# Filler matmuls on the tensor engine inside every turn of the edge loop, written to part of the spare PSUM bank

A Trainium2 kernel in raw Bass, reviewed for correctness before it was run.

## The reference

~~~python
import numpy as np
import jax
import jax.numpy as jnp
def _softmax(x, axis=-1):
    return jax.nn.softmax(x, axis=axis)
def _gelu(x):
    return jax.nn.gelu(x, approximate=True)
def _silu(x):
    return jax.nn.silu(x)
def _sigmoid(x):
    return jax.nn.sigmoid(x)
def _layernorm(x, axis=-1, eps=1e-05):
    m = jnp.mean(x, axis=axis, keepdims=True)
    v = jnp.var(x, axis=axis, keepdims=True)
    return (x - m) / jnp.sqrt(v + eps)
def _scatter_add(tgt, idx, src, axis=0):
    return tgt.at[idx].add(src)
def _segment_sum(src, seg, n):
    return jax.ops.segment_sum(src, seg, n)
kernel_name = 'mk_gnn_resnorm_d1_gnn_r8_36cd62'
def setup_inputs(seed: int=0):
    np.random.seed(seed)
    _w = jnp.asarray
    def _rec_inputs():
        import jax
        import jax.numpy as jnp
        _gk = jax.random.key(seed)
        x = -0.000202 + 1 * jax.random.normal(jax.random.fold_in(_gk, 1), (12500, 128), jnp.float32)
        _s = jax.random.randint(jax.random.fold_in(_gk, 2), (100000,), 0, 12500, jnp.int32)
        _d = jax.random.randint(jax.random.fold_in(_gk, 3), (100000,), 0, 12500, jnp.int32)
        _loop = jnp.arange(12500, dtype=jnp.int32)
        src = jnp.concatenate([_s, _d, _loop])
        dst = jnp.concatenate([_d, _s, _loop])
        _o = jnp.argsort(dst, stable=True)
        src = src[_o]
        dst = dst[_o]
        edge_attr_128 = -4.21973e-05 + 0.999841 * jax.random.normal(jax.random.fold_in(_gk, 11), (212500, 128), jnp.float32)
        return (x, src, dst, edge_attr_128)
    x, src, dst, edge_attr_128 = _rec_inputs()
    def _L0_gnn_setup():
        import jax, jax.numpy as jnp
        import numpy as np
        NUM_HEADS = 8
        BN_EPS = 1e-05
        ATTN_EPS = 1e-06
        key = jax.random.key(seed)
        N, E, D = (6250, 75000, 128)
        ks = jax.random.split(key, 7)
        s = 1.0 / np.sqrt(D).astype(np.float32)
        return {'x': jax.random.normal(ks[0], (N, D), jnp.float32), 'edge_attr': jax.random.normal(ks[1], (E, D), jnp.float32), 'WQ': jax.random.normal(ks[2], (D, D), jnp.float32) * s, 'WK': jax.random.normal(ks[3], (D, D), jnp.float32) * s, 'WV': jax.random.normal(ks[4], (D, D), jnp.float32) * s, 'WE': jax.random.normal(ks[5], (D, D), jnp.float32) * s, 'bn_gamma': jnp.ones((D,), jnp.float32), 'bn_beta': jnp.zeros((D,), jnp.float32), 'edge_index': jax.random.randint(ks[6], (2, E), 0, N, dtype=jnp.int32)}
    _L0_gnn_all = _L0_gnn_setup()
    _L0_gnn_in = {k: v for k, v in _L0_gnn_all.items() if k in ('WQ', 'WK', 'WV', 'WE', 'bn_gamma', 'bn_beta')}
    del _L0_gnn_all
    return {'x': x, 'src': src, 'dst': dst, 'edge_attr_128': edge_attr_128, 'L0_gnn_WQ': _L0_gnn_in['WQ'], 'L0_gnn_WK': _L0_gnn_in['WK'], 'L0_gnn_WV': _L0_gnn_in['WV'], 'L0_gnn_WE': _L0_gnn_in['WE'], 'L0_gnn_bn_gamma': _L0_gnn_in['bn_gamma'], 'L0_gnn_bn_beta': _L0_gnn_in['bn_beta']}
def reference(x, src, dst, edge_attr_128, L0_gnn_WQ, L0_gnn_WK, L0_gnn_WV, L0_gnn_WE, L0_gnn_bn_gamma, L0_gnn_bn_beta):
    import jax
    import jax.numpy as jnp
    def _L0_gnn_ref(x, edge_attr, WQ, WK, WV, WE, bn_gamma, bn_beta, edge_index):
        import jax, jax.numpy as jnp
        import numpy as np
        NUM_HEADS = 8
        BN_EPS = 1e-05
        ATTN_EPS = 1e-06
        N, D = x.shape
        H = NUM_HEADS
        dh = D // H
        Q = (x @ WQ).reshape(N, H, dh)
        K = (x @ WK).reshape(N, H, dh)
        V = (x @ WV).reshape(N, H, dh)
        Eh = (edge_attr @ WE).reshape(-1, H, dh)
        src, dst = (edge_index[0], edge_index[1])
        score = K[src] * Q[dst] / jnp.sqrt(jnp.float32(dh)) * Eh
        score = jnp.exp(jnp.clip(score.sum(-1, keepdims=True), -5.0, 5.0))
        msg = V[src] * score
        wV = jax.ops.segment_sum(msg, dst, num_segments=N)
        Z = jax.ops.segment_sum(score, dst, num_segments=N)
        h_attn = (wV / (Z + ATTN_EPS)).reshape(N, D)
        h = x + h_attn
        mean = h.mean(axis=0)
        var = jnp.mean((h - mean) ** 2, axis=0)
        return (h - mean) * jax.lax.rsqrt(var + BN_EPS) * bn_gamma + bn_beta
    edge_index = jnp.stack([src, dst])
    x = _layernorm(x + _L0_gnn_ref(x, edge_attr_128, L0_gnn_WQ, L0_gnn_WK, L0_gnn_WV, L0_gnn_WE, L0_gnn_bn_gamma, L0_gnn_bn_beta, edge_index), axis=-1)
    return x
_drawn_inputs = setup_inputs
def setup_inputs(seed=0):
    import zlib
    import numpy as np
    out = dict(_drawn_inputs(seed))
    spreads = {'L0_gnn_bn_gamma': (1.0, 0.2), 'L0_gnn_bn_beta': (0.0, 0.1)}
    factors = {}
    for name, (base, spread) in spreads.items():
        noise = np.random.default_rng([zlib.crc32(name.encode()), seed]).standard_normal(out[name].shape)
        drawn = base * np.exp(spread * noise) if base else spread * noise
        out[name] = jnp.asarray(drawn.astype(out[name].dtype))
    for name, factor in factors.items():
        out[name] = (out[name] * factor).astype(out[name].dtype)
    return out
~~~

## The kernel before

This version passed the check below.

Parts that the change does not touch are left out, as marked.

~~~python
P = 128
HEADS = 8
TILES = 4
EG = P * TILES
WIN = 42
PARTS = 3
ROWS = WIN * PARTS
SLOTS = 16
EARS = 8
QUAD = 4
HEAD = 1
LIFT = 12
SOON = 32
RAWS = 2
IDLE = {13: 18, 14: 6, 15: 16}
TURNED = {13: 3, 14: 5, 15: 8}
PACE = (2, 3, 5, 7, 8, 10, 12, 15, 17, 19)
NB = 512
BLK = 480
LAG = 5
SHIFT = 8
REACH = 640
HALF = 128
FAR = -(1 << 20)
E_REAL = 212500
BN_EPS = 1e-5
ATTN_EPS = 1e-6
LN_EPS = 1e-5
def build(nc, x, xT, src, dst, dst_rows, first, first_tiles, edgeT, wq, wk, wv, we, gamma, beta, out):
    from contextlib import ExitStack
    import concourse.bass as bass
    from concourse import mybir
    F32, I32, BF16 = mybir.dt.float32, mybir.dt.int32, mybir.dt.bfloat16
    ALU = mybir.AluOpType
    ACT = mybir.ActivationFunctionType
    AX = mybir.AxisListType
    ds = bass.ds
    N, D = out.shape
    NX = xT.shape[1]
    NG = edgeT.shape[0] * QUAD
    NT = NG * TILES
    E = E_REAL
    DH = D // HEADS
    KV = 2 * D
    TURNS = NG // SLOTS
    LAST_TILES = -(-(E - (NG - 1) * EG) // P)
    CHUNKS = -(-N // NB)
    SWEEP = -(-N // (2 * HALF))
    NPAD = SWEEP * 2 * HALF
    LASTB = N - (TURNS - 1) * BLK
    MOST = LASTB // TILES
    ZW = BLK + REACH + WIN
    PIECE = TILES * KV
    ROOM0 = SLOTS - LIFT
    PIECES = -(-N // PIECE)
    LOADS = [(0, 512), (512, 1024), (1024, 2048), (2048, 4096), (4096, 6144), (6144, 8192), (8192, 10240), (10240, N)]
    assert D == P and SLOTS % EARS == 0 and EARS % QUAD == 0 and NG % SLOTS == 0 and ROWS <= P and NT == src.shape[1] and LASTB <= NB and (N - (CHUNKS - 1) * NB) % TILES == 0
    assert REACH + WIN <= 2 * BLK and NX == (TURNS + 1) * BLK and 0 < PIECES - LIFT < ROOM0 - 1 and LASTB % TILES == 0
    with ExitStack() as ctx:
        def sb(name, shape, dt=F32):
            return ctx.enter_context(nc.sbuf_tensor(name, shape, dt))
        def bank(name):
            return ctx.enter_context(nc.psum_tensor(name, [P, 512], F32))
        def sem(name):
            return ctx.enter_context(nc.semaphore(name))
        kv_rows = nc.dram_tensor("kv_rows", (N, KV), F32).ap()
        q_rows = nc.dram_tensor("q_rows", (NX, PARTS * D), BF16).ap()
        q_parts = q_rows.rearrange("n (k d) -> (n k) d", k=PARTS)
        rel_rows = nc.dram_tensor("rel_rows", (NG, EG), BF16).ap()
        z_far = nc.dram_tensor("z_far", (HEADS, N), F32).ap()
        spare_ps = bank("spare_ps")
        qe_ps = [bank(f"qe_ps{b}") for b in range(2)]
        eh_ps = [bank(f"eh_ps{b}") for b in range(2)]
        agg_ps = [bank(f"agg_ps{b}") for b in range(2)]
        aux_ps = bank("aux_ps")
        ZROWS = TILES * HEADS
        msg_ps = [agg_ps[b][:, 0:WIN] for b in range(2)]
        z_ps = [agg_ps[b][0:ZROWS, 64:64 + TILES * WIN] for b in range(2)]
        zT_ps = aux_ps[:, BLK:BLK + TILES * HEADS]
        places_ps = [agg_ps[b][:, 256:256 + WIN] for b in range(2)]
        zero_ps = spare_ps[0:ZROWS, 0:TILES]
        in_ps = agg_ps[0][0:1, 320:321]
        score_ps = [qe_ps[b][:, 0:TILES * HEADS] for b in range(2)]
        proj_ps = [agg_ps, qe_ps, eh_ps]
        q_ps = [aux_ps, spare_ps]
        yT_ps = [spare_ps] + qe_ps + eh_ps + agg_ps + [aux_ps]
        acc = sb("acc", [P, NPAD])
        ring = sb("ring", [P, SLOTS * PIECE])
        kv = ring[:, :].rearrange("p (s j d) -> p s j d", s=SLOTS, j=TILES)
        ea = sb("ea", [P, EARS, EG])
        src_t = sb("src_t", [P, NT], I32)
        rel_t = sb("rel_t", [P, NT])
        dst_t = rel_t[:, :].bitcast(I32)
        first_t = sb("first_t", [P, NG], I32)
        ident = sb("ident", [P, P])
        centre = sb("centre", [P, P])
        ones = sb("ones", [P, 1])
        iota = sb("iota", [P, HALF])
        iota_i = sb("iota_i", [P, HALF], I32)
        minus_w = sb("minus_w", [P, 1])
        sel0 = sb("sel0", [ZROWS + HEADS, HEADS])
        w_kv = sb("w_kv", [P, KV])
        w_q = sb("w_q", [P, D])
        we_sb = sb("we_sb", [P, D])
        gam = sb("gam", [P, 1])
        bet = sb("bet", [P, 1])
        eps_attn = sb("eps_attn", [P, 1])
        eps_bn = sb("eps_bn", [P, 1])
        eps_ln = sb("eps_ln", [P, 1])
        inside = sb("inside", [P, 1])
        stray_i = sb("stray_i", [1, 1], I32)
        q_win = sb("q_win", [ROWS, EARS, D], BF16)
        rel_wide = sb("rel_wide", [P, EARS // QUAD, QUAD * EG], BF16)
        ohT = sb("ohT", [ROWS, 4, EG], BF16)
        onehot = sb("onehot", [P, 8, TILES, WIN])
        kq = sb("kq", [P, TILES, D])
        ssum = sb("ssum", [P, TILES * HEADS])
        sclip = sb("sclip", [P, 2, TILES * HEADS])
        score = sb("score", [P, 4, TILES * HEADS])
        xq = sb("xq", [P, BLK])
        q_st = sb("q_st", [P, 2, TILES, PARTS, D], BF16)
        q_rest = sb("q_rest", [P, TILES, D])
        z_live = sb("z_live", [P, TILES, ZW])
        xs = sb("xs", [P, NB])
        z_eps = sb("z_eps", [P, TILES * HEADS])
        z_rec = sb("z_rec", [P, TILES * HEADS])
        z_wide = sb("z_wide", [P, TILES * HEADS, DH])
        hstat = sb("hstat", [P, TURNS, 6])
        bn = sb("bn", [P, 8])
        ysq = sb("ysq", [P, 2, 2 * TILES])
        ystd = sb("ystd", [P, 2, 2 * TILES])
        yrec = sb("yrec", [P, 2, 2 * TILES])
        xT_early = acc
        low, both = (ea[:, k:k + 4, :].rearrange("p s e -> p (s e)")[:, 0:NT] for k in (0, 4))
        ZP = 80
        zeros = ea[0:ZP, 0:3, :].rearrange("p s e -> p (s e)")[:, 0:HEADS * N // ZP]
        base_i = ring[:, (SLOTS - 1) * PIECE:(SLOTS - 1) * PIECE + NG + SLOTS].bitcast(I32)
        hi_i = ring[:, (SLOTS - 2) * PIECE:(SLOTS - 2) * PIECE + NG].bitcast(I32)
        mid_i = ring[:, (SLOTS - 2) * PIECE + NG:(SLOTS - 2) * PIECE + 2 * NG].bitcast(I32)
        KVB = 8
        TP = NT // P
        dst_r = z_live[:, :, :].rearrange("p c n -> p (c n)")[:, 0:NT].bitcast(I32)
        rel_r = rel_wide[:, :, :].rearrange("p s e -> p (s e)")[:, 0:NT]
        first_r, low_r, high_r, mid_r = (sb(f"{k}_r", [P, TP], I32) for k in ("first", "low", "high", "mid"))
        turn_r, lag_r, end_r = (sb(f"{k}_r", [P, TP]) for k in ("turn", "lag", "end"))
        steps_i = xq[:, BLK - WIN:BLK].bitcast(I32)
        steps = xq[:, BLK - 2 * WIN:BLK - WIN]
        tile_i = xq[:, 0:TP * TURNS].bitcast(I32)
        raw = sb("raw", [P, RAWS, EG])
        more_raw = onehot[:, :, :, :].rearrange("p s j w -> p (s j w)")[:, 0:(KVB - ROOM0 - RAWS) * EG].rearrange("p (s e) -> p s e", e=EG)
        lift_x = [xs[:, :], z_wide[:, :, :].rearrange("p q d -> p (q d)")]
        lift_t = [spare_ps, aux_ps]
        lift_ps = [qe_ps, eh_ps]
        x_low = ring[:, ROOM0 * PIECE:SLOTS * PIECE]
        x_high = ring[:, 0:(PIECES - LIFT) * PIECE]
        y_one = ea[:, 0:4, :]
        y_sum = ea[:, 4:8, :]
        y_sq = [z_wide[:, :, :].rearrange("p q d -> p (q d)"), kq[:, :, :].rearrange("p j d -> p (j d)")]
        BANKS = len(yT_ps)
        PAIRS = TURNS // 2
        o_rows = ring[:, (ROOM0 - 2) * PIECE:ROOM0 * PIECE].rearrange("p (s j d) -> p s j d", s=4, j=TILES)
        ident_zero = sem("ident_zero")
        consts_made = sem("consts_made")
        consts_cast = sem("consts_cast")
        w_landed = sem("w_landed")
        wqe_landed = sem("wqe_landed")
        idx_landed = [sem(f"idx_landed{k}") for k in range(3)]
        ends_landed = sem("ends_landed")
        gb_landed = sem("gb_landed")
        x_landed = [sem(f"x_landed{k}") for k in range(len(LOADS))]
        proj_ready = sem("proj_ready")
        proj_low = sem("proj_low")
        proj_high = sem("proj_high")
        kv_stored = [sem(f"kv_stored{s}") for s in range(KVB)]
        setup_step = sem("setup_step")
        inside_done = sem("inside_done")
        inside_sum = sem("inside_sum")
        stray_known = sem("stray_known")
        acc_clear = sem("acc_clear")
        zeros_made = sem("zeros_made")
        z_zeroed = sem("z_zeroed")
        zps_clear = sem("zps_clear")
        wq_scaled = sem("wq_scaled")
        xq_landed = sem("xq_landed")
        q_ready = sem("q_ready")
        q_hi = sem("q_hi")
        q_rem = sem("q_rem")
        q_mid = sem("q_mid")
        q_lo = sem("q_lo")
        q_stored = sem("q_stored")
        ea_landed = [sem(f"ea_landed{s}") for s in range(EARS // QUAD)]
        win_landed = [sem(f"win_landed{s}") for s in range(EARS)]
        kv_landed = [sem(f"kv_landed{s}") for s in range(SLOTS)]
        lift_turned = sem("lift_turned")
        lift_copied = sem("lift_copied")
        onehot_done = sem("onehot_done")
        rows_landed = sem("rows_landed")
        tile_step = sem("tile_step")
        rel_made = sem("rel_made")
        rel_stored = sem("rel_stored")
        rel_landed = [sem(f"rel_landed{s}") for s in range(EARS // QUAD)]
        ohT_squared = sem("ohT_squared")
        ohT_made = sem("ohT_made")
        qe_ready = sem("qe_ready")
        eh_ready = sem("eh_ready")
        kq_done = sem("kq_done")
        prod_done = sem("prod_done")
        ssum_done = sem("ssum_done")
        clip_done = sem("clip_done")
        exp_done = sem("exp_done")
        score_kept = sem("score_kept")
        msg_done = sem("msg_done")
        agg_ready = sem("agg_ready")
        agg_added = sem("agg_added")
        fin_x = sem("fin_x")
        fin_z = sem("fin_z")
        z_turned = sem("z_turned")
        z_shifted = sem("z_shifted")
        z_moved = sem("z_moved")
        zr_done = sem("zr_done")
        zw_done = sem("zw_done")
        rT_turned = sem("rT_turned")
        att_done = sem("att_done")
        h_done = sem("h_done")
        hstat_done = sem("hstat_done")
        st_begun = sem("st_begun")
        st_cleared = sem("st_cleared")
        st_loaded = sem("st_loaded")
        st_bounded = sem("st_bounded")
        st_gathering = sem("st_gathering")
        st_gathered = sem("st_gathered")
        st_turned = sem("st_turned")
        st_copied = sem("st_copied")
        st_products = sem("st_products")
        st_step = sem("st_step")
        st_clip = sem("st_clip")
        st_exp = sem("st_exp")
        st_keyed = sem("st_keyed")
        st_onehots = sem("st_onehots")
        st_summed = sem("st_summed")
        st_added = sem("st_added")
        st_stored = sem("st_stored")
        st_src, st_dst, st_safe = (sb(f"st_{k}", [P, TILES], I32) for k in ("src", "dst", "safe"))
        st_low, st_in, st_key, st_key_hi = (sb(f"st_{k}", [P, TILES]) for k in ("low", "in", "key", "key_hi"))
        st_ea = ea[:, 0, :]
        st_kv = ea[:, 1:3, :].rearrange("p s e -> p (s e)").rearrange("p (j d) -> p j d", j=TILES)
        st_onehot = ea[:, 3:5, :].rearrange("p s e -> p (s e)").rearrange("p (j d) -> p j d", j=TILES)
        st_x = ea[:, 5, :].rearrange("p (j d) -> p j d", j=TILES)
        st_xT = ea[:, 6, :]
        st_z = ring[0:HEADS, HEAD * PIECE:HEAD * PIECE + NPAD]
        assert HEAD * PIECE + NPAD <= SLOTS * PIECE
        late_landed = [sem(f"late_landed{k}") for k in range(PIECES)]
        bn_step = sem("bn_step")
        bn_std = sem("bn_std")
        y1_done = sem("y1_done")
        y_done = sem("y_done")
# ... lines 257 to 263 left out
        def strays(eng, before, group_body, after, count_of=NG):
            eng.wait_ge(stray_known, 1)
            count = eng.value_load(stray_i[0:1, 0:1], min_val=0, max_val=E)
            with eng.If(count > 0):
                before()
                with eng.Fori(0, count_of) as g:
# ... lines 270 to 280 left out
        def late(lo, hi):
            cut = LIFT * PIECE
            return x_low[:, lo:hi] if hi <= cut else x_high[:, lo - cut:hi - cut]
        def early(n, count):
            return isinstance(n, int) and n < count
        def tiles_of(n):
            return LAST_TILES if isinstance(n, int) and n == NG - 1 else TILES
# ... lines 288 to 308 left out
        def _(sp):
# ... lines 310 to 360 left out
            def load_places(t, u):
                _, s, n = group(t, u)
                half = s // QUAD % (EARS // QUAD)
                if not early(n, EARS):
                    sp.wait_ge(ohT_squared, n - EARS + QUAD)
                four = rel_rows[ds(n, QUAD), :].rearrange("(a g) e -> a (g e)", a=1).to_broadcast([P, QUAD * EG])
                sp.dma_start(rel_wide[:, half, :], four).then_inc(rel_landed[half], 16)
            def load_edges(t, u, quad):
                _, s, n = group(t, u)
                half = s // QUAD % (EARS // QUAD)
                if not early(n, EARS):
                    sp.wait_ge(eh_ready, n - EARS + QUAD)
                four = ea[:, half * QUAD:(half + 1) * QUAD, :].rearrange("p s e -> p (s e)")
                sp.dma_start(four, edgeT[ds(quad, 1), :, :].rearrange("a d e -> (a d) e")).then_inc(ea_landed[half], 16)
            def load_range(t, u):
                _, s, n = group(t, u)
                node = sp.value_load(first_t[0:1, ds(n, 1)], min_val=0, max_val=N - WIN)
                if not early(n, EARS):
                    sp.wait_ge(qe_ready, n - EARS + 1)
                sp.dma_start(q_win[:, s % EARS, :], q_parts[ds(node * PARTS, ROWS), :]).then_inc(win_landed[s % EARS], 16)
# ... lines 381 to 428 left out
        def _(pool):
            nc.gpsimd.memset(ident[:, :], 0.0).then_inc(ident_zero, 1)
            nc.gpsimd.memset(zeros, 0.0).then_inc(zeros_made, 1)
            pool.wait_ge(ident_zero, 1)
            nc.gpsimd.affine_select(out=ident[:, :], in_=ident[:, :], compare_op=ALU.not_equal, fill=1.0, base=0,
                                    pattern=[[-1, P]], channel_multiplier=1).then_inc(consts_made, 1)
            nc.gpsimd.iota(iota_i[:, :], pattern=[[1, HALF]], base=0, channel_multiplier=0).then_inc(consts_made, 1)
# ... lines 436 to 505 left out
        def _(act):
# ... lines 507 to 513 left out
            QP = BLK // TILES
# ... lines 515 to 535 left out
            def place(t, u, k):
                turn, s, n = group(t, u, k)
                half = s // QUAD % (EARS // QUAD)
                if s % QUAD == 0:
                    act.wait_ge(rel_landed[half], 16 * twice(turn, s))
                if not early(n, 4):
                    act.wait_ge(qe_ready, n - 3)
                nc.scalar.activation(ohT[:, s % 4, :], rel_wide[0:ROWS, half, s % QUAD * EG:(s % QUAD + 1) * EG], ACT.Square, bias=minus_w[0:ROWS, :]).then_inc(ohT_squared, 1)
                act.wait_ge(ohT_squared, n + 1)
                nc.scalar.activation(ohT[:, s % 4, :], ohT[:, s % 4, :], ACT.Relu, scale=-1.0, bias=ones[0:ROWS, :]).then_inc(ohT_made, 1)
            def exponent(t, u):
# ... lines 547 to 549 left out
                nc.scalar.activation(score_ps[s % 2][:, 0:sums], sclip[:, s % 2, 0:sums], ACT.Exp).then_inc(exp_done, 1)
                if not early(n, 4):
                    act.wait_ge(agg_ready, n - 3)
                nc.scalar.activation(score[:, s % 4, 0:sums], sclip[:, s % 2, 0:sums], ACT.Exp).then_inc(score_kept, 1)
# ... lines 554 to 632 left out
        def _(pe):
            QP = BLK // TILES
            def project_q(q, rows, size):
                for j in range(TILES):
                    last = pe.matmul(q[0:size // TILES, j * D:(j + 1) * D], rows[:, j:size:TILES], w_q[:, :], start=True, stop=True)
                last.then_inc(q_ready, 1)
            pe.wait_ge(w_landed, 32)
            for c in range(CHUNKS):
                parts = nodes_of(c)
                pe.wait_ge(x_landed[load_of(c)], 16)
                for half in range(2):
                    if c >= 3:
                        pe.wait_ge((proj_low, proj_high)[half], c - 2)
                    for j in (2 * half, 2 * half + 1):
                        rows = xT_early[:, c * NB + j:c * NB + parts * TILES:TILES]
                        last = pe.matmul(proj_ps[c % 3][half][0:parts, (j % 2) * KV:(j % 2 + 1) * KV], rows, w_kv[:, :], start=True, stop=True)
                    last.then_inc(proj_ready, 1)
                if c == 1:
# ... lines 651 to 655 left out
            pe.wait_ge(inside_done, 1)
            pe.wait_ge(q_rem, 2)
            pe.matmul(in_ps, ones[:, :], inside[:, :], start=True, stop=True).then_inc(inside_sum, 1)
            def stray_products(g):
                pe.wait_ge(st_loaded, 48 * (g + 1))
                pe.wait_ge(st_gathered, 16 * 2 * TILES * (g + 1))
                for j in range(TILES):
                    op = pe.transpose(aux_ps[:, j * P:(j + 1) * P], st_x[:, j, :], ident[:, :])
                op.then_inc(st_turned, 1)
                for j in range(TILES):
                    pe.matmul(eh_ps[0][:, j * P:(j + 1) * P], st_ea[:, j * P:(j + 1) * P], we_sb[:, :], start=True, stop=True)
                pe.wait_ge(st_copied, g + 1)
                for j in range(TILES):
                    op = pe.matmul(eh_ps[1][:, j * P:(j + 1) * P], st_xT[:, j * P:(j + 1) * P], w_q[:, :], start=True, stop=True)
                op.then_inc(st_products, 1)
                def sweep(v):
                    pe.wait_ge(st_onehots, g * SWEEP + v + 1)
                    for j in range(TILES):
                        pe.matmul(qe_ps[0][:, 0:2 * HALF], st_kv[:, j, D:KV], st_onehot[:, j, :], start=(j == 0), stop=(j == TILES - 1))
                    for j in range(TILES):
                        op = pe.matmul(qe_ps[1][0:HEADS, 0:2 * HALF], score[:, 0, j * HEADS:(j + 1) * HEADS], st_onehot[:, j, :], start=(j == 0), stop=(j == TILES - 1))
                    op.then_inc(st_summed, 1)
                with pe.Fori(0, SWEEP) as v:
                    sweep(v)
            strays(pe, lambda: None, stray_products, lambda: pe.wait_ge(st_gathered, 16 * TILES * (2 * NG + LIFT)))
            pe.wait_ge(st_begun, 1)
            pe.wait_ge(zps_clear, 4)
            pe.wait_ge(consts_cast, 1)
            pe.wait_ge(wqe_landed, 32)
            pe.sem_inc(z_turned, 1)
            def lift_turn(g):
                pe.wait_ge(kv_landed[room_of(g)], 16 * TILES)
                if g >= 2:
                    pe.wait_ge(lift_copied, g - 1)
                for j in range(TILES):
                    last = pe.transpose(lift_t[g % 2][:, j * P:(j + 1) * P], raw_of(g, j), ident[:, :])
                last.then_inc(lift_turned, 1)
            def lift_project(g):
                pe.wait_ge(lift_copied, g + 1)
                for half in range(2):
                    if g >= 2:
                        pe.wait_ge((proj_low, proj_high)[half], CHUNKS + g - 1)
                    for j in (2 * half, 2 * half + 1):
                        last = pe.matmul(lift_ps[g % 2][half][:, (j % 2) * KV:(j % 2 + 1) * KV], lift_x[g % 2][:, j * P:(j + 1) * P], w_kv[:, :], start=True, stop=True)
                    last.then_inc(proj_ready, 1)
            lift_turn(0)
            for g in range(LIFT):
                if g + 1 < LIFT:
                    lift_turn(g + 1)
                lift_project(g)
            pe.wait_ge(proj_low, CHUNKS + LIFT)
            pe.wait_ge(proj_high, CHUNKS + LIFT)
            def spread_q(t, u, k):
                turn, s, n = group(t, u, k)
                pe.wait_ge(win_landed[s % EARS], 16 * twice(turn, s))
                pe.wait_ge(ohT_made, n + 1)
                for j in range(tiles_of(n)):
                    last = pe.matmul(qe_ps[s % 2][:, j * P:(j + 1) * P], ohT[:, s % 4, j * P:(j + 1) * P], q_win[:, s % EARS, :], start=True, stop=True)
                last.then_inc(qe_ready, 1)
            def edge_product(t, u, k):
                turn, s, n = group(t, u, k)
                if s % QUAD == 0:
                    pe.wait_ge(ea_landed[s // QUAD % (EARS // QUAD)], 16 * twice(turn, s))
                if not early(n, 2):
                    pe.wait_ge(prod_done, n - 1)
                for j in range(tiles_of(n)):
                    last = pe.matmul(eh_ps[s % 2][:, j * P:(j + 1) * P], ea[:, s % EARS, j * P:(j + 1) * P], we_sb[:, :], start=True, stop=True)
                last.then_inc(eh_ready, 1)
            def sum_range(t, u):
                _, s, n = group(t, u)
                pe.wait_ge(score_kept, n + 1)
                pe.wait_ge(msg_done, n + 1)
                for j in range(tiles_of(n)):
                    pe.matmul(msg_ps[s % 2], kv[:, room_of(s), j, D:KV], onehot[:, s % 8, j, :], start=(j == 0), stop=(j == tiles_of(n) - 1))
                places = onehot[:, s % 8, 0:tiles_of(n)].rearrange("p j w -> p (j w)")
                sums = z_ps[s % 2][0:tiles_of(n) * HEADS, 0:tiles_of(n) * WIN]
                pe.matmul(sums, score[:, s % 4, 0:tiles_of(n) * HEADS], places, start=True, stop=True).then_inc(agg_ready, 1)
            def turn_z(t, added, parts):
                pe.wait_ge(fin_z, 16 * t)
                pe.wait_ge(agg_added, added)
                for j in range(TILES):
                    to = zT_ps[0:parts, j * HEADS:(j + 1) * HEADS]
                    for c in range(TILES):
                        pick = sel0 if c == 0 else ident[0:ZROWS, c * HEADS:(c + 1) * HEADS]
                        rows = ZROWS + HEADS if c == 0 else ZROWS
                        last = pe.matmul(to, z_live[0:rows, c, j * parts:(j + 1) * parts], pick[0:rows, :], start=(c == 0), stop=(c == TILES - 1))
                last.then_inc(z_turned, 1)
            def turn_back(t, parts):
                pe.wait_ge(zw_done, t)
                for j in range(TILES):
                    quarter = z_wide[0:parts, j * HEADS:(j + 1) * HEADS, :].rearrange("p h d -> p (h d)")
                    last = pe.transpose(aux_ps[:, j * parts:(j + 1) * parts], quarter, ident[0:parts, 0:parts])
                last.then_inc(rT_turned, 1)
            def edge_turn(t):
                turn = t if isinstance(t, int) else None
                left = SLOTS if turn == TURNS - 1 else 2 * SLOTS
                for u in range(SLOTS):
                    if u == 1 and turn != TURNS - 1:
                        pe.wait_ge(xq_landed, 16 * (t + 1))
                        project_q(aux_ps, xq, BLK)
                    if turn != 0:
                        if u == 7:
                            turn_z(t, t * SLOTS + LAG, QP)
                        if u == 12:
                            turn_back(t, QP)
                    if u + 2 < left:
                        edge_product(t, u, 2)
                    sum_range(t, u)
                    if u + 2 < left:
                        spread_q(t, u, 2)
                    if turn == TURNS - 1 and u in IDLE:
                        keep_on(IDLE[u])
            def keep_on(count):
                for _ in range(count):
                    pe.matmul(spare_ps[:, 0:D], ohT[:, 0, 0:P], q_win[:, 0, :], start=True, stop=True)
            for u in range(2):
                edge_product(0, u, 0)
                spread_q(0, u, 0)
            edge_turn(0)
            with pe.Fori(1, TURNS - 1) as t:
                edge_turn(t)
            edge_turn(TURNS - 1)
            turn_z(TURNS, NG, LASTB // TILES)
            turn_back(TURNS, LASTB // TILES)
            for k in range(TURNS):
                s, size = k % 4, size_of(k)
                pe.wait_ge(y_done, k + 1)
                if k >= BANKS:
                    pe.wait_ge(o_done, k - BANKS + 1)
                for j in range(TILES):
                    last = pe.matmul(yT_ps[k % BANKS][0:size // TILES, j * P:(j + 1) * P], y_sum[:, s, j * (size // TILES):(j + 1) * (size // TILES)], centre[:, :], start=True, stop=True)
                last.then_inc(yT_ready, 1)
        @block.vector
        def _(dve):
            QP = BLK // TILES
            nc.vector.memset(ones[:, :], 1.0)
            nc.vector.memset(eps_attn[:, :], ATTN_EPS)
            nc.vector.memset(eps_bn[:, :], BN_EPS)
            nc.vector.memset(eps_ln[:, :], LN_EPS)
            dve.wait_ge(consts_made, 5)
            nc.vector.tensor_scalar(centre[:, :], ident[:, :], -1.0 / D, None, ALU.add)
            nc.vector.tensor_tensor(sel0[:, :], ident[0:ZROWS + HEADS, 0:HEADS], ident[0:ZROWS + HEADS, ZROWS:ZROWS + HEADS], ALU.add)
            nc.vector.tensor_scalar(steps, steps_i, 0.0, None, ALU.is_ge).then_inc(setup_step, 1)
            dve.wait_ge(setup_step, 1)
            nc.vector.tensor_reduce(minus_w[:, :], steps, AX.X, ALU.add).then_inc(setup_step, 1)
            dve.wait_ge(setup_step, 2)
            nc.vector.tensor_scalar(minus_w[:, :], minus_w[:, :], -1.0, None, ALU.mult)
            nc.vector.tensor_copy(iota[:, :], iota_i[:, :]).then_inc(consts_cast, 1)
            tiles = tile_i.rearrange("p (i w) -> p i w", w=TURNS)
            for k, (reached, count, lag) in enumerate(((kq, turn_r, 0), (q_rest, lag_r, (SLOTS - LAG) * TILES))):
                flags = reached[:, :, :].rearrange("p j d -> p (j d)")[:, 0:TP * TURNS].rearrange("p (i w) -> p i w", w=TURNS)
                nc.vector.tensor_scalar(flags, tiles, float(-lag), None, ALU.is_ge).then_inc(tile_step, 1)
                dve.wait_ge(tile_step, 2 * k + 1)
                nc.vector.tensor_reduce(count[:, :], flags, AX.X, ALU.add).then_inc(tile_step, 1)
            dve.wait_ge(tile_step, 4)
            nc.vector.tensor_scalar(low_r[:, :], lag_r[:, :], float(BLK), float(-BLK), ALU.mult, ALU.add).then_inc(tile_step, 1)
            nc.vector.tensor_scalar(end_r[:, :], turn_r[:, :], float(BLK), float(REACH), ALU.mult, ALU.add).then_inc(tile_step, 1)
            dve.wait_ge(tile_step, 6)
            nc.vector.tensor_scalar(high_r[:, :], end_r[:, :], float(N - WIN), None, ALU.min).then_inc(tile_step, 1)
            dve.wait_ge(wqe_landed, 32)
            nc.vector.tensor_scalar(w_q[:, :], w_q[:, :], DH ** -0.5, None, ALU.mult).then_inc(wq_scaled, 1)
            def remainder(k, b, q, rest, parts):
                dve.wait_ge(q_hi, k + 1)
                whole = q[0:parts, :].rearrange("p (j d) -> p j d", j=TILES)
                nc.vector.tensor_tensor(rest[0:parts], whole, q_st[0:parts, b, :, 0, :], ALU.subtract).then_inc(q_rem, 1)
            def lowest(k, b, rest, parts):
                dve.wait_ge(q_mid, k + 1)
                nc.vector.tensor_tensor(q_st[0:parts, b, :, 2, :], rest[0:parts], q_st[0:parts, b, :, 1, :], ALU.subtract).then_inc(q_lo, 1)
            def clear(c):
                hi = c * NB + nodes_of(c) * TILES if c < CHUNKS - 1 else NPAD
                nc.vector.memset(acc[:, c * NB:hi], 0.0).then_inc(acc_clear, 1)
            for c in range(CHUNKS):
                parts = nodes_of(c)
                dve.wait_ge(proj_ready, 2 * c + 2)
                if c >= KVB:
                    dve.wait_ge(kv_stored[c % KVB], 16 * (c // KVB))
                rows = kv[0:parts, c % KVB, 2:4, :].rearrange("p j d -> p (j d)")
                nc.vector.tensor_copy(rows, proj_ps[c % 3][1][0:parts, :]).then_inc(proj_high, 1)
                if c == 2:
                    remainder(0, 0, q_ps[0], q_rest, QP)
                    remainder(1, 1, q_ps[1], kq, QP)
                if c == 3:
                    lowest(0, 0, q_rest, QP)
                    lowest(1, 1, kq, QP)
                if c >= 2:
                    if c == 2:
                        dve.wait_ge(q_ready, 2)
                    clear(c - 2)
                if c == 7:
                    dve.wait_ge(ends_landed, 32)
                    nc.vector.tensor_scalar(hi_i, base_i[:, SLOTS:SLOTS + NG], float(REACH), float(N - WIN), ALU.add, ALU.min).then_inc(setup_step, 1)
                    nc.vector.tensor_tensor(mid_i, first_t[:, :], base_i[:, SLOTS - LAG:SLOTS - LAG + NG], ALU.max).then_inc(setup_step, 1)
                if c == 8:
                    dve.wait_ge(setup_step, 4)
                    nc.vector.tensor_tensor(first_t[:, :], mid_i, hi_i, ALU.min).then_inc(setup_step, 1)
                if c == 10:
                    dve.wait_ge(setup_step, 5)
                    wide = first_t[:, :].unsqueeze(2).to_broadcast([P, NG, TILES])
                    nc.vector.tensor_tensor(rel_t[:, :].rearrange("p (g j) -> p g j", j=TILES), dst_t.rearrange("p (g j) -> p g j", j=TILES), wide, ALU.subtract).then_inc(setup_step, 1)
                if c == 11:
                    dve.wait_ge(rows_landed, 32)
                    dve.wait_ge(tile_step, 7)
                    nc.vector.tensor_tensor(mid_r[:, :], first_r[:, :], low_r[:, :], ALU.max).then_inc(tile_step, 1)
                if c == 12:
                    dve.wait_ge(tile_step, 8)
                    nc.vector.tensor_tensor(first_r[:, :], mid_r[:, :], high_r[:, :], ALU.min).then_inc(tile_step, 1)
                    dve.wait_ge(tile_step, 9)
                    wide = first_r[:, :].unsqueeze(2).to_broadcast([P, TP, P])
                    nc.vector.tensor_tensor(rel_r.rearrange("p (i e) -> p i e", e=P), dst_r.rearrange("p (i e) -> p i e", e=P), wide, ALU.subtract).then_inc(rel_made, 1)
                if c == 13:
                    dve.wait_ge(setup_step, 6)
                    dve.wait_ge(z_zeroed, 16)
                    nc.vector.tensor_scalar(low, rel_t[:, :], 0.0, None, ALU.is_ge).then_inc(setup_step, 1)
                if c == 16:
                    dve.wait_ge(setup_step, 7)
                    nc.vector.scalar_tensor_tensor(out=both, in0=rel_t[:, :], scalar=float(WIN), in1=low,
                                                   op0=ALU.is_lt, op1=ALU.mult, accum_out=inside[:, :]).then_inc(inside_done, 1)
            clear(CHUNKS - 2)
            clear(CHUNKS - 1)
            dve.wait_ge(inside_sum, 1)
            nc.vector.tensor_scalar(stray_i[:, :], in_ps, -1.0, float(E), ALU.mult, ALU.add).then_inc(stray_known, 1)
# ... lines 877 to 893 left out
            def stray_sums(g):
                STEPS = 8
# ... lines 896 to 917 left out
                KEYS = 2 * (SWEEP + 1)
# ... lines 919 to 945 left out
            def one_hot(t, u, k, b):
                _, s, n = group(t, u, k)
                if not early(n, 8):
                    dve.wait_ge(agg_ready, n - 7)
                places = places_ps[b].unsqueeze(1).to_broadcast([P, TILES, WIN])
# ... lines 951 to 955 left out
            def add_range(t, u, k, node):
                turn, s, n = group(t, u, k)
                dve.wait_ge(agg_ready, n + 1)
                if not early(n, 1):
                    dve.wait_ge(agg_added, n)
                place = nc.s_assert_within(node - turn * BLK + (BLK if s < SHIFT else 0), 0, ZW - WIN,
# ... lines 962 to 993 left out
            def edge_turn(t):
                turn = t if isinstance(t, int) else None
                left = SLOTS if turn == TURNS - 1 else 2 * SLOTS
                for u in range(SLOTS):
# ... lines 998 to 1009 left out
                    nc.vector.tensor_tensor(rows, kv[:, room, 0:tiles, 0:D], qe, ALU.mult).then_inc(kq_done, 1)
                    if not early(n, 2):
                        node = range_of(t, u, -2)
                    dve.wait_ge(eh_ready, n + 1)
# ... lines 1014 to 1020 left out
                    nc.vector.tensor_scalar(sclip[:, b, 0:sums], ssum[:, 0:sums], -5.0, 5.0, ALU.max, ALU.min).then_inc(clip_done, 1)
                    if not early(n, 2):
                        add_range(t, u, -2, node)
                    if u + 3 < left:
# ... lines 1025 to 1103 left out
def kernel(**inputs):
# ... lines 1105 to 1130 left out
    for name, a in laid.items():
        a = np.ascontiguousarray(a)
        arrays[f"in_{name}"] = a
        args.append(nc.dram_tensor(f"in_{name}", a.shape, mybir.dt.from_np(a.dtype), kind="ExternalInput").ap())
    args.append(nc.dram_tensor("out", x.shape, mybir.dt.from_np(x.dtype), kind="ExternalOutput").ap())
# ... lines 1136 to 1139 left out
~~~

## The change

The edge loop leaves the tensor engine idle between its per-group products, so its clock can fall back to half rate. The change issues short bursts of bf16 matmuls around `edge_product` in each step, except two of the steps that already carry extra tensor work. The operands are the identity matrix viewed as bf16, which is always resident. The results go to columns of `spare_ps` that no instruction reads in the edge loop, so no semaphore or data path is meant to change.

~~~diff
--- before.py
+++ after.py
@@ -12,8 +12,9 @@
 LIFT = 12
 SOON = 32
 RAWS = 2
 IDLE = {13: 18, 14: 6, 15: 16}
+WARM = 5
 TURNED = {13: 3, 14: 5, 15: 8}
 PACE = (2, 3, 5, 7, 8, 10, 12, 15, 17, 19)
 NB = 512
 BLK = 480
@@ -78,8 +79,9 @@
         z_ps = [agg_ps[b][0:ZROWS, 64:64 + TILES * WIN] for b in range(2)]
         zT_ps = aux_ps[:, BLK:BLK + TILES * HEADS]
         places_ps = [agg_ps[b][:, 256:256 + WIN] for b in range(2)]
         zero_ps = spare_ps[0:ZROWS, 0:TILES]
+        unread_ps = spare_ps[:, 2 * P:4 * P]
         in_ps = agg_ps[0][0:1, 320:321]
         score_ps = [qe_ps[b][:, 0:TILES * HEADS] for b in range(2)]
         proj_ps = [agg_ps, qe_ps, eh_ps]
         q_ps = [aux_ps, spare_ps]
@@ -147,8 +149,9 @@
         steps = xq[:, BLK - 2 * WIN:BLK - WIN]
         tile_i = xq[:, 0:TP * TURNS].bitcast(I32)
         raw = sb("raw", [P, RAWS, EG])
         more_raw = onehot[:, :, :, :].rearrange("p s j w -> p (s j w)")[:, 0:(KVB - ROOM0 - RAWS) * EG].rearrange("p (s e) -> p s e", e=EG)
+        ident_bf = ident[:, :].bitcast(BF16)
         lift_x = [xs[:, :], z_wide[:, :, :].rearrange("p q d -> p (q d)")]
         lift_t = [spare_ps, aux_ps]
         lift_ps = [qe_ps, eh_ps]
         x_low = ring[:, ROOM0 * PIECE:SLOTS * PIECE]
@@ -757,18 +760,26 @@
                         if u == 7:
                             turn_z(t, t * SLOTS + LAG, QP)
                         if u == 12:
                             turn_back(t, QP)
+                    filled = u in (1, 7)
+                    if not filled:
+                        keep_warm(WARM)
                     if u + 2 < left:
                         edge_product(t, u, 2)
+                    if not filled:
+                        keep_warm(WARM)
                     sum_range(t, u)
                     if u + 2 < left:
                         spread_q(t, u, 2)
                     if turn == TURNS - 1 and u in IDLE:
                         keep_on(IDLE[u])
             def keep_on(count):
                 for _ in range(count):
                     pe.matmul(spare_ps[:, 0:D], ohT[:, 0, 0:P], q_win[:, 0, :], start=True, stop=True)
+            def keep_warm(count):
+                for _ in range(count):
+                    pe.matmul(unread_ps, ident_bf[:, 0:P], ident_bf, start=True, stop=True)
             for u in range(2):
                 edge_product(0, u, 0)
                 spread_q(0, u, 0)
             edge_turn(0)
~~~

## The check

The check is the build for the chip, then a run in the instruction-level simulator with its race detector on. The run must end, and the outputs must be finite and agree with the reference within bounds. The ways it can end:

A. it passes
B. a data race: two accesses to the same memory (SBUF, PSUM or DRAM) that nothing orders, a PSUM bank conflict among them
C. a semaphore race: a wait that different increments can meet, or an increment or clear that is not ordered with a wait and can change what the wait sees
D. deadlock or hang: instructions wait on each other for ever, whether the build finds the cycle, the simulator stops, or the run times out
E. NaN or inf turns up in an output or on the way
F. wrong values: finite, but they differ from the reference by more than the check allows
G. a read of memory that was never written or still holds another tile's data, or an access out of bounds
H. the build refuses the kernel: no space, an operand or instruction that the hardware rules do not allow, or a check of the builder such as low-precision accumulation
I. the chip stops the program with an error

## The review, before the run

**Operands and shapes.** `ident` is fp32 [128, 128], so `ident[:, :].bitcast(BF16)` should be [128, 256]. The stationary operand is [128, 128], the moving one [128, 256], and `unread_ps` is `spare_ps[:, 256:512]`, 256 fp32 columns in one bank. This assumes that a narrowing bitcast doubles the last dimension. The halves of fp32 1.0 read as bf16 0 and 1, so every product is finite.

**Order of the operand.** Pool writes `ident`, counted in `consts_made`. DVE waits for 5, then raises `consts_cast`, and PE waits `consts_cast` before the lift. Nothing shown writes `ident` later. Safe.

**Python scope.** `keep_warm` is defined before `edge_turn(0)` is called. Safe.

**Semaphores.** The fillers neither wait nor increment, so every count is unchanged and no cycle can appear. Each ordinary turn gains 14 × 10 = 140 matmuls of 256 columns, which delays but cannot block.

**Written bits.** `start=True` clears the bits of the whole bank in the written quadrants, but not its data. No accumulation group is open in `spare_ps` during the loop; `msg_ps`, `z_ps` and `zT_ps` lie in other banks.

**Earlier and later users of `spare_ps`.**
- `q_ps[1]`: PE waits `q_rem` 2 before `in_ps`, long before the loop. Safe.
- `lift_t[0]`: `lift_project` waits `lift_copied` g + 1 for every g. Safe.
- `keep_on` and `yT_ps[0]`: written by PE itself, in program order. Safe.
- `zero_ps = spare_ps[0:ZROWS, 0:TILES]`: 32 partitions × 4 columns. This one is not closed.

**`zero_ps`.** Its shape fits a zero source broadcast over `z_live[0:32, 0:4, width]`. `z_live` must move by `BLK` once per turn: `add_range` uses `node - turn * BLK + (BLK if s < SHIFT else 0)`, so group 7 adds at the old offset and group 8 at the new one. After the move, 1162 − 480 = 682 columns are kept and 480 fresh ones need zeros. A PSUM constant is a natural source for ScalarE. The readers are in lines left out, so this is an inference. Two visible facts support it. The filler avoids columns 0:4 although `keep_on` writes `spare_ps[:, 0:D]`, and `keep_on` runs only in the last turn from u = 13, after that turn's move.

Different columns do not help. The Trainium skill's PSUM page says that two engines on the same bank and 32-partition quadrant collide even at disjoint columns. The filler writes all 128 partitions, so it covers quadrant 0, where `zero_ps` lies. The kernel elsewhere respects this rule: `places_ps` keeps one copy of the same constant in each `agg_ps` bank, and `one_hot` is told which copy to read.

**Can existing waits order it?** The move falls after `add_range` of group 7, which DVE runs at its step u = 9, and before group 8, at u = 10. Skipping u = 1 and u = 7 does not cover that window. At PE steps 9 and 10 there are four bursts of five. Among PE's waits before them are those on `score_kept` and `msg_done` of the preceding group and `prod_done` for buffer reuse. For the first three of those bursts, none of these follows the clear of `z_live`. In the other direction, `z_turned` from u = 7 orders only the bursts before it, not those at u = 8 to 10. A clear of 4 × 480 = 1920 elements per partition lasts about 1.6 µs on ScalarE, long enough to meet a burst in some of the 26 turns. The old loop did not write this bank until `keep_on`, so it needed no such wait.

**Numerics.** `zero_ps` columns 0:4 are not overwritten, so values would stay right apart from the collision.

Least trust: `unread_ps` sharing a bank with `zero_ps`, with `keep_warm` unguarded. If `zero_ps` is used only in setup, the change is harmless.

Chances: A 0.31, B 0.60, C 0.01, D 0.01, E 0.01, F 0.01, G 0.01, H 0.03, I 0.01.

Forecast: B.

## The result

The version failed with a data race.

~~~text
PsumBankConflict: PSUM bank conflict (core 0): PE WRITE(spare_ps) and the earlier DVE WRITE(spare_ps) both use PSUM bank 0, partitions 0-31, and nothing orders them: the earlier instruction is DVE instruction #99 and engine PE is only synchronized with DVE instructions through #98. Two engines may not access one 2048-byte PSUM bank within the same 32-partition quadrant at the same time, reads included and whether or not their bytes overlap (here partitions 0-31 on DVE and 0-127 on PE): the bank is one single-ported RAM per partition and the hardware does not arbitrate. On trn2 the NEFF runs to completion and NRT reports TRAINIUM_NC_ERROR_TYPE_PSUM_COLLISION (NRT_EXEC_COMPLETED_WITH_ERR, code 1004), a colliding read can return corrupted data and a colliding Activation or DVE write is mostly dropped; measured for every pairing of a PE write, an Activation read or write and a DVE read or write in one block, clean across quadrants and across banks. Order the two with a semaphore wait, or put them on different banks. (neuron-cc's scheduler fences such pairs, in a pass concourse does not run; Tile serializes the accesses to each PSUM bank.)
Prior Instruction I-10264 : DVE Memset wait:S[lift_copied]>=12 out=[dt.float32@spare_ps_set:[[512, 32], [1, 4]]] mode=Const constant=0  update:S[z_moved]++1
Current Instruction I-8339 :  PE Matmult out=[dt.float32@spare_ps_set+256:[[512, 128], [1, 256]]] in=[dt.bfloat16@ident_set:[[256, 128], [1, 256]], dt.bfloat16@ident_set:[[256, 128], [1, 128]]] start_tensor_calc=True stop_tensor_calc=True tile_size=(128, 128) tile_position=(0, 0) 
~~~

## The repair

A later version passed the same check. Against the failing version:

~~~diff
--- before.py
+++ after.py
@@ -74,19 +74,19 @@
         eh_ps = [bank(f"eh_ps{b}") for b in range(2)]
         agg_ps = [bank(f"agg_ps{b}") for b in range(2)]
         aux_ps = bank("aux_ps")
         ZROWS = TILES * HEADS
         msg_ps = [agg_ps[b][:, 0:WIN] for b in range(2)]
         z_ps = [agg_ps[b][0:ZROWS, 64:64 + TILES * WIN] for b in range(2)]
         zT_ps = aux_ps[:, BLK:BLK + TILES * HEADS]
         places_ps = [agg_ps[b][:, 256:256 + WIN] for b in range(2)]
         zero_ps = spare_ps[0:ZROWS, 0:TILES]
-        unread_ps = spare_ps[:, 2 * P:4 * P]
+        unread_ps = spare_ps[P // 2:P, 2 * P:4 * P]
         in_ps = agg_ps[0][0:1, 320:321]
         score_ps = [qe_ps[b][:, 0:TILES * HEADS] for b in range(2)]
         proj_ps = [agg_ps, qe_ps, eh_ps]
         q_ps = [aux_ps, spare_ps]
         yT_ps = [spare_ps] + qe_ps + eh_ps + agg_ps + [aux_ps]
         acc = sb("acc", [P, NPAD])
         ring = sb("ring", [P, SLOTS * PIECE])
         kv = ring[:, :].rearrange("p (s j d) -> p s j d", s=SLOTS, j=TILES)
         ea = sb("ea", [P, EARS, EG])
@@ -772,19 +772,19 @@
                     if u + 2 < left:
                         spread_q(t, u, 2)
                     if turn == TURNS - 1 and u in IDLE:
                         keep_on(IDLE[u])
             def keep_on(count):
                 for _ in range(count):
                     pe.matmul(spare_ps[:, 0:D], ohT[:, 0, 0:P], q_win[:, 0, :], start=True, stop=True)
             def keep_warm(count):
                 for _ in range(count):
-                    pe.matmul(unread_ps, ident_bf[:, 0:P], ident_bf, start=True, stop=True)
+                    pe.matmul(unread_ps, ident_bf[:, 0:P // 2], ident_bf, start=True, stop=True)
             for u in range(2):
                 edge_product(0, u, 0)
                 spread_q(0, u, 0)
             edge_turn(0)
             with pe.Fori(1, TURNS - 1) as t:
                 edge_turn(t)
             edge_turn(TURNS - 1)
             turn_z(TURNS, NG, LASTB // TILES)
             turn_back(TURNS, LASTB // TILES)
~~~

## Which parts matter

Each of these was run through the same check:

- only the part of the repair at lines 83 to 83 (from `unread_ps = spare_ps[:, 2 * P:4 * P]`) of the failing version: was refused by the build ("AssertionError: matmul output partition dimension mismatch: expected 128 (lhsT free dimension), but got 64 /   line 635, in build: @block.tensor /   line 785, in _: edge_turn(0)")
- only the part of the repair at lines 781 to 781 (from `pe.matmul(unread_ps, ident_bf[:, 0:P], ident_bf, start=True, stop=True`) of the failing version: was refused by the build ("AssertionError: matmul output partition dimension mismatch: expected 64 (lhsT free dimension), but got 128 /   line 635, in build: @block.tensor /   line 785, in _: edge_turn(0)")

## Why

The fault is that `keep_warm` writes PSUM bank 0 on all 128 partitions, while `zero_ps` occupies part of the same bank.

The lines involved are:
- `unread_ps = spare_ps[:, 2 * P:4 * P]`, which is columns 256 to 511 on partitions 0 to 127.
- `zero_ps = spare_ps[0:ZROWS, 0:TILES]`, which is columns 0 to 3 on partitions 0 to 31, because `ZROWS` is 4 × 8 = 32.
- `pe.matmul(unread_ps, ident_bf[:, 0:P], ident_bf, start=True, stop=True)`, which follows no new wait.

The bytes are disjoint. The rule goes by bank and 32-partition quadrant, and both accesses use bank 0, quadrant 0.

The message names the two writes. The earlier one is a DVE `Memset` with output `[[512, 32], [1, 4]]`, which is the shape of `zero_ps`. It waits for `lift_copied` at 12, which is `LIFT`, and then raises `z_moved`. It has to follow the last lift transpose into this bank: `lift_t = [spare_ps, aux_ps]` makes the even lift groups transpose into all four 128-column blocks of `spare_ps`, over these columns. The other access is a filler matmul at `spare_ps_set+256` over 128 partitions.

On PE, `lift_project(11)` also waits for `lift_copied` at 12, so the same count releases both engines. PE then waits only for `proj_low` and `proj_high`, up to `CHUNKS + LIFT`. Before the first burst in code order, at u = 0 of `edge_turn(0)`, come only `ea_landed`, `win_landed` and `ohT_made`. The PE code shown never waits on `z_moved`. The tool puts the memset at DVE #99 and PE's knowledge at #98. It would fit if #98 were the last copy counted by `proj_high`, but the DVE lines of the lift are left out.

The version before did not need this order at the start of the loop. On PE its loop wrote `spare_ps` only through `keep_on`, in the last turn from u = 13, and it passed.

The repair moves the filler to `spare_ps[P // 2:P, 2 * P:4 * P]`, partitions 64 to 127, which are quadrants 2 and 3. It also halves the stationary operand to `ident_bf[:, 0:P // 2]`, since its column count sets the output partitions.

The first line removes the conflict and the second keeps the shapes legal. Neither stands alone: each was refused by the build with a partition mismatch, "expected 128 (lhsT free dimension), but got 64" and the reverse. Those runs show that the two lines belong together. They do not test the race separately.

This is a cure and not a silenced check. The PSUM page of the Trainium skill reports accesses to different quadrants of one bank as clean, and says that a `first_mm` matmul clears bits only in the quadrants it writes. No wait was added, because the filler no longer shares a quadrant with `zero_ps`. The bank's other users in the shown code, `q_ps[1]`, `lift_t[0]`, `keep_on` and `yT_ps[0]`, are ordered with PE by the waits shown or by program order.

Three things stay open. The message does not say which burst collided. The readers of `zero_ps` are in lines left out, so a second conflict in the loop, between a filler and such a read, is neither shown nor excluded. A PE wait before the loop on the `z_moved` count that this memset raises would order it, but whether it would be enough is not run.

## On a chip

It could do harm on a chip if the memset and a filler overlap in time. The Trainium skill's PSUM page says that with such a collision the run completes with status 1004 and that a colliding VectorE write is mostly dropped, so `zero_ps` might not hold zeros. No run on a chip is shown.

## The review in hindsight

The forecast was right, and so was the pair of buffers. The deciding step was to drop column addresses and compare bank and quadrant: "The filler writes all 128 partitions, so it covers quadrant 0, where `zero_ps` lies."

The access it expected was another one. The review looked for a ScalarE read of `zero_ps` in the middle of a turn and spent its timing argument on u = 9 and 10. The tool stopped at the DVE write that fills `zero_ps`. The review never asked when that write happens, although the shown code bounds it: `lift_turn` overwrites all of `spare_ps` for even groups, so zeros needed afterwards must be written after the last such transpose has been copied out. PE's shown waits from there to the first burst name no semaphore for that fill.

For the same reason its closing condition, "If `zero_ps` is used only in setup, the change is harmless", is unsound. The fill alone, not ordered with the loop's bursts, is enough for the conflict. Its safe line for `lift_t[0]` is correct about the lift's own copies, but it covers only those and says nothing of the refill after them.

## What to carry to other kernels

When a change adds PSUM writes to unused columns, list every other user of that bank by 32-partition quadrant, constants included, because disjoint columns give no protection. For each such user look for the last writer as well as the readers. If an earlier phase overwrites a constant kept in the bank, it must be refilled after that phase before its next use, and a new writer on another engine in the same quadrant needs an order with the refill. Moving a dummy output to quadrants that nobody else uses can replace the wait, but the stationary operand's column count must match the new number of output partitions.
